# A change to a kernel

A Trainium2 kernel in raw Bass. Each change is traced through the code before it is run; then its result is given, and at the end why.

## The inputs

The reference program's inputs, by name, type and shape:

~~~text
x: float32 [64, 128, 128]
ctx_768: float32 [64, 77, 96]
L0_xattn_w_q: float32 [128, 1024]
L0_xattn_w_kv: float32 [96, 2048]
L0_xattn_w_out: float32 [1024, 128]
L0_xattn_b_out: float32 [128]
L0_ffn_router_w: float32 [8, 128]
L0_ffn_w1: float32 [8, 176, 128]
L0_ffn_w2: float32 [8, 128, 176]
L0_ffn_w3: float32 [8, 176, 128]
L0_ffn_sw1: float32 [176, 128]
L0_ffn_sw2: float32 [128, 176]
L0_ffn_sw3: float32 [176, 128]
~~~

## The kernel

This version passes the check below. Parts that the changes do not touch are left out, as marked.

~~~python
import numpy as np
import concourse.bass as bass
from concourse import mybir
from contextlib import ExitStack
NB, NQ, D = 64, 128, 128
NK, DC = 77, 96
H, DH = 16, 64
E, I = 8, 176
GB = 4
HK = H * NK
KR = 96
IC = I - 128
# ... lines 13 to 33 left out
NTHR = max(PART) * NQ // GRAN
RING = 16
SCR = 8
K_RANK = 0
K_CAP = K_RANK + CB * E
K_THR = K_CAP + E
K_TRI = K_THR + NTHR
K_IOTA = K_TRI + E * E
NKC = K_IOTA + max(PGRAN)
ROUTED = [g // 2 for g in PGRAN]
NR = sum(ROUTED)
NS = NB // GB
# ... lines 46 to 52 stand in the diff
T_ALL = T_RK + CB * E
T_END = T_ALL + E
S_CHOOSE, S_PLACE, S_SCATTER = CB + 5, CB + 9, CB + 11
S_AMAX, S_W13 = 9, 12
def program(nc, x_d, ctx_d, wq_d, wk_d, wv_d, wo_d, bo_d, rw_d, w1_d, w3_d, w2_d,
            ident_d, kc_d, hc_d, zero_d, out_d):
    F, R, HF, U, I32 = (mybir.dt.float32, mybir.dt.float32r, mybir.dt.float16,
                        mybir.dt.uint32, mybir.dt.int32)
    ACT, ALU, AX = mybir.ActivationFunctionType, mybir.AluOpType, mybir.AxisListType
    ds = bass.ds
    stack = ExitStack()
    with stack:
# ... lines 65 to 73 left out
        X = sb("X", [128, NB, D])
        ctx_raw_t = sb("ctx_raw", [128, NB * NK])
        wv_hi = sb("wv_hi", [DC, H * DH], R)
        wv_lo = sb("wv_lo", [DC, H * DH], R)
        wo_hi = sb("wo_hi", [128, 8, D], HF)
        wo_lo = sb("wo_lo", [128, 8, D], HF)
        cg_hi = sb("cg_hi", [DC, GB * NK], R)
        cg_lo = sb("cg_lo", [DC, GB * NK], R)
        cv_hi = sb("cv_hi", [DC, 2, NK], R)
        cv_lo = sb("cv_lo", [DC, 2, NK], R)
        xln = sb("xln", [128, 2, D])
        x2f = sb("x2f", [128, 2, D])
        xTm = sb("xTm", [128, 2, T_END])
# ... lines 87 to 104 left out
        ident = sb("ident", [128, 128])
# ... lines 106 to 108 left out
        w13A = {(w, k): sb(f"w{w}A_{k}", [128, WE], HF) for w in (1, 3) for k in ("hi", "lo")}
        w13C = {k: sb(f"wC_{k}", [128, E + 1, 128], HF) for k in ("hi", "lo")}
# ... lines 111 to 114 left out
        low3 = sb("low3", [4, 2])
        sc = sb("sc", [128, 8])
        so = sb("so", [128, 5])
        fs = sb("fs", [128, 24])
# ... lines 119 to 135 left out
        with ExitStack() as phase_a:
            def early(name, shape, dt=F):
                return phase_a.enter_context(nc.sbuf_tensor(name, shape, dt))
            a_hi = early("a_hi", [128, H * D], R)
            a_lo = early("a_lo", [128, H * D], R)
            G = early("G", [128, 2 * GB, H, NK])
# ... lines 142 to 158 left out
        wide3 = prod[:, :, :, :].rearrange("p k b e -> p (k b e)")
        ctx_raw = ctx_raw_t[0:DC, :]
# ... lines 161 to 165 left out
        wv_raw = P_flat[0:DC, 0:H * DH]
        X_flat = X[:, :, :].rearrange("p b n -> p (b n)")
        wk_raw = X_flat[0:DH, XP[2] * D:XP[2] * D + H * DC]
# ... lines 169 to 175 left out
        SB = [bank(f"S{p}") for p in range(3)]
        QB = [bank(f"Q{p}") for p in range(2)]
        WB = [bank(f"W{p}") for p in range(3)]
        names = ("ld_x0 ld_x1 ld_x2 ld_x3 ld_ctx0 ld_ctx1 ld_ctx2 ld_qk0 ld_qk1 ld_wv ld_wo ld_w1 ld_w3 ld_id "
                 "ld_w2e ld_w2 ld_kc ld_hc zs zx0 zx1 zx2 st_out "
                 "amax_zero amax_done amax_all m_turn m_low m_wide m_pow scale_step wv_lo_done "
                 "wo_hi_done wo_lo_done a_mm a_hi_done a_lo_done wv_hi_done half_set ones_set pt_zero "
                 "amax_f_done amax_f_all f_step w13_scaled w13_hi_done w13_lo_done w2_done hC_zero "
                 "s_S s_V s_G s_O s_PT s_out s_xT turn_hi turn_lo "
                 "a_G a_Vhi a_exp a_PThi a_Ohi a_xT a_cg a_cv a_x2h p_cv "
                 "d_max d_sub d_Vlo d_rec d_On d_PTlo d_res d_bn d_aggr d_cg d_tab d_step d_gate d_posy "
# ... lines 187 to 190 left out
        names += [f"sc{k}_{r}" for k in range(2) for r in range(SCR)] + [f"xp{r}" for r in range(4)] + [f"ga{r}" for r in range(YR)]
        s = {n: sem(n) for n in names}
        FIRST, LAST = -GB, NB + 1
        P_END = [sum(PART[:p + 1]) // CB - 1 for p in range(NP)]
        P_START = [0] + [c + 1 for c in P_END[:-1]]
        TAB_SLOT = [CB * c + S_PLACE + 2 - (2 if c == NCH - 1 else 0) for c in P_END]
        TAB_PIECES = 12
        TAB_AT = []
        for first in TAB_SLOT:
            first = max(first, TAB_AT[-1][-1] + 1 if TAB_AT else 0)
            TAB_AT.append([t for t in range(first, NB + 6 * CB) if t % CB in (1, 2, 3, 4) or t > NB][:TAB_PIECES])
        TAIL = max(NB + S_SCATTER, TAB_AT[-1][-1] + 1)
        ORDER = list(range(P_START[-1] * CB // GB, NS)) + list(range(P_START[-1] * CB // GB))
        def on(t, lo, hi):
            return lo <= t < hi
        def wait(eng, name, value):
# ... lines 207 to 219 stand in the diff
                eng.wait_ge(s["ld_x0" if b < XP[1] else "ld_x1"], 16)
            else:
                eng.wait_ge(s[f"ld_x{2 + k % 2}"], 16 * (k // 2 + 1))
        SOONER = 2
        PLACE_AT = {CB * c + S_PLACE - (SOONER if c == NCH - 1 else 0): c for c in range(NCH)}
        CHOOSE_AT = {}
        for c in range(NCH):
            for k in range(4):
                CHOOSE_AT.setdefault(CB * c + S_CHOOSE + (k // 2 if c == NCH - 1 else k), []).append((c, k))
        def turns(t):
            return on(t + 1, 0, NB), on(t - 4, 0, NB), on(t - 5, 0, NB), t in PLACE_AT
        def turn_count(t):
            return sum(any(turns(u)) for u in range(-1, t + 1))
        def turn_cols(t):
            x, x2, lg, pre = turns(t)
            lo = 0 if x else T_X2 if x2 else T_LG if lg else T_RK
            return lo, (T_END if pre else T_RK if lg else T_LG if x2 else T_X2)
        def scattered(eng, b):
            for k in range(2):
                wait(eng, f"sc{k}_{b % SCR}", 16 * (b // SCR + 1))
# ... lines 240 to 252 left out
        Y_TWO = LAST_TURN - LAST
        def y_bank(m):
            return QB[1] if m > Y_TWO and m % 2 else WB[2]
# ... lines 256 to 277 left out
        def _(sp):
            for k, (lo, hi) in enumerate(((0, 4), (4, H))):
                sp.dma_start(wk_raw[:, lo * DC:hi * DC], wk_d[:, lo * DC:hi * DC]).then_inc(s[f"ld_qk{k}"], 16)
                sp.dma_start(wq_raw[:, lo * D:hi * D], wq_d[:, lo * D:hi * D]).then_inc(s[f"ld_qk{k}"], 16)
            for k, (lo, hi) in enumerate(CP):
                sp.dma_start(ctx_raw[:, lo * NK:hi * NK], ctx_d[:, lo * NK:hi * NK]).then_inc(s[f"ld_ctx{k}"], 16)
                if k == 0:
                    sp.dma_start(wv_raw, wv_d).then_inc(s["ld_wv"], 16)
                    sp.dma_start(X[:, 0:XP[1], :], x_d[:, 0:XP[1], :]).then_inc(s["ld_x0"], 16)
                    sp.dma_start(ident[:, :], ident_d).then_inc(s["ld_id"], 16)
# ... lines 288 to 291 left out
            sp.dma_start(X[:, XP[1]:XP[2], :], x_d[:, XP[1]:XP[2], :]).then_inc(s["ld_x1"], 16)
# ... lines 293 to 298 left out
            def turn_heads(t):
                wait(sp, "s_out", t - 1)
                for name, half_, to, of in (("turn_hi", "a_Ohi", OT_hi, O_hi), ("turn_lo", "p_Olo", OT_lo, O_lo)):
                    sp.wait_ge(s[half_], 2 * t)
                    sp.dma_start(to[:, :, :], of[:, :], transpose=True).then_inc(s[name], 16)
# ... lines 304 to 308 left out
            def load_x(k):
# ... lines 310 to 317 left out
                sp.dma_start(X[:, lo:hi, :], x_d[:, lo:hi, :]).then_inc(s[f"ld_x{2 + k % 2}"], 16)
            EDGE_SLOTS = 4
            def clear_edges(t):
                for p in range(NP):
                    i = t - TAB_AT[p][8] - 2
                    if not on(i, 0, EDGE_SLOTS):
# ... lines 324 to 363 left out
            def store_out(i):
# ... lines 365 to 367 left out
                sp.dma_start(out_d[:, k * GB:(k + 1) * GB, :], X[:, k * GB:(k + 1) * GB, :]).then_inc(s["st_out"], 16)
            for t in range(1, LAST + 1):
                if t in (10, 12, 14, 16)[:NP]:
                    sp.dma_start(xs_d[(t - 10) // 2][E * CAP:E * CAP + E * GRAN, :], zero_d).then_inc(s["zs"], 16)
                if on(t, 1, NB + 1):
                    turn_heads(t)
                if on(t - 4, 0, NB):
# ... lines 375 to 378 left out
                if on(t, NB - GB, NB - GB + 3):
# ... lines 380 to 384 left out
                if on(t, NB - GB + 2, LAST):
                    load_rows(t - NB + GB - 1)
            for n in range(NI + LAG + 2):
                if on(n - LAG - 1, 0, NR):
# ... lines 389 to 391 left out
                if n > 0:
                    clear_edges(LAST + n)
                if on(LAST + n - 8, LAST - 3, NB):
                    store_rows(LAST + n - 8)
# ... lines 396 to 399 left out
        def _(pool):
# ... lines 401 to 416 left out
            def members(c):
                pool.wait_ge(s["d_pick"], c + 1)
                if c > 0:
                    pool.wait_ge(s["s_xT"], turn_count(CB * (c - 1) + S_PLACE))
                pool.tensor_tensor(mh[:, :, :], pk[:, 0, :, :], pk[:, 1, :, :], ALU.add).then_inc(s["p_M"], 1)
            def place(c, t):
                now = xTm[:, (t + 1) % 2, :]
                at = kc[:, K_CAP:K_CAP + E] if c in P_START else base[:, c, :]
                pool.wait_ge(s["a_xT"], turn_count(t))
                step(pool.tensor_tensor(posx[:, :, :], now[:, T_RK:T_ALL].rearrange("p (b e) -> p b e", e=E),
                                        at.unsqueeze(1).broadcast_to([128, CB, E]), ALU.add))
                pool.tensor_tensor(base[:, c + 1, :], now[:, T_ALL:T_END], at, ALU.add).then_inc(s["p_base"], 1)
# ... lines 429 to 437 left out
            def index(of, b, k):
                col = k * CB + b % CB
                return bass.IndirectOffsetOnAxis(ap=of[:, b // CB, col:col + 1], axis=0)
            def scatter(b, k):
                pool.indirect_dma_start(out=xs_d[batch_part(b)][:, :], out_offset=index(pos, b, k), in_=x2cat[:, b % RING, :],
                                        in_offset=None).then_inc(s[f"sc{k}_{b % SCR}"], 16)
            def scatters(t):
                b = t - S_SCATTER
                if on(b, 0, NB):
                    pool.wait_ge(s["p_pos"], b // CB + 1)
                    pool.wait_ge(s["p_x2lo"], b + 1)
                    if t > LAST:
# ... lines 450 to 453 left out
            def x2_rows(t):
                b = t - 4
                pool.wait_ge(s["p_rstd"], t + 2)
                pool.wait_ge(s["d_res"], b + 1)
                if b >= 2:
                    pool.wait_ge(s["s_xT"], turn_count(t - 2))
                    pool.wait_ge(s["a_x2h"], b - 1)
                k = (t - 1) % 2
                pool.tensor_scalar(x2f[:, b % 2, :], X[:, b, :], mv[:, k, 1, 0:1], rstd[:, k, 1:2],
# ... lines 463 to 474 left out
            def logits_out(t):
                b = t - 5
                pool.wait_ge(s["a_xT"], turn_count(t))
# ... lines 478 to 486 left out
            def context_low(t):
                pool.wait_ge(s["a_cg"], (t + 8) // GB)
                pool.tensor_tensor(cg_lo[:, :], ctx_raw[:, (t + 4) * NK:(t + 4 + GB) * NK], cg_hi[:, :].bitcast(F),
                                   ALU.subtract).then_inc(s["p_cg"], 1)
            def slot(t):
                if t in PLACE_AT:
                    members(PLACE_AT[t])
                if on(t, -1, NB - 1):
# ... lines 495 to 497 left out
                    wait(pool, "s_xT", turn_count(t - 2))
                    pool.tensor_scalar(xln[:, (t + 1) % 2, :], X[:, t + 1, :], mv[:, k, 0, 0:1], rstd[:, k, 0:1],
                                       ALU.subtract, ALU.mult).then_inc(s["p_xln"], 1)
                    wait(pool, "a_cv", t + 2)
                    pool.tensor_tensor(cv_lo[:, (t + 1) % 2, :], ctx_raw[:, (t + 1) * NK:(t + 2) * NK],
                                       cv_hi[:, (t + 1) % 2, :].bitcast(F), ALU.subtract).then_inc(s["p_cv"], 1)
                if on(t - 4, 0, NB):
                    x2_rows(t)
                if on(t, 1, NB + 1):
# ... lines 507 to 509 left out
                    wait(pool, "d_res", t - 2)
                    pool.tensor_tensor(xb[:, (t + 1) % 2, :], X[:, t - 1, :], bo[:, :], ALU.add).then_inc(s["p_xb"], 1)
                if on(t, 1, NB + 1):
                    O_low(t)
                if on(t + 1, 0, NB - GB) and t % GB == GB - 1:
                    context_low(t + 1)
                scatters(t)
                if on(t - 4, 0, NB):
                    x2_low(t)
                if on(t, -2, NB + 3):
                    spread(t)
                if on(t - 5, 0, NB):
# ... lines 522 to 526 left out
                if on(t, S_W13 + 2, S_W13 + 6):
# ... lines 528 to 531 left out
                        pool.tensor_tensor(w13A[w, "lo"][:, :], raw[:, 0:WE], w13A[w, "hi"][:, :],
                                           ALU.subtract).then_inc(s["w13_lo_done"], 1)
                    else:
                        at = slice(0, CG) if w == 1 else slice(CG, 2 * CG)
                        pool.tensor_tensor(w13C["lo"][:, :, at], raw[:, WE:].rearrange("p (e n) -> p e n", n=CG),
                                           w13C["hi"][:, :, at], ALU.subtract).then_inc(s["w13_lo_done"], 1)
            for t in range(FIRST, LAST + 1):
# ... lines 539 to 542 left out
                if t == LAST:
# ... lines 544 to 559 left out
            for t in range(LAST + 1, TAIL + 1):
# ... lines 561 to 579 left out
        def _(act):
            def context_high(t):
                act.wait_ge(s["ld_ctx0" if t == FIRST else "ld_ctx1"], 16)
                if t == 0:
                    act.wait_ge(s["ld_ctx2"], 16)
                wait(act, "s_G", 4 * (t + 4))
                act.activation(cg_hi[:, :], ctx_raw[:, ds((t + 4) * NK, GB * NK)], ACT.Copy).then_inc(s["a_cg"], 1)
            for q in range(4):
                act.wait_ge(s["a_mm"], q + 1)
                act.activation(a_hi[0:DC, q * 512:(q + 1) * 512], [*SB, QB[0]][q][0:DC, :], ACT.Copy,
                               scale=DH ** -0.5 / SX).then_inc(s["a_hi_done"], 1)
                if q == 1:
                    context_high(FIRST)
            act.wait_ge(s["ld_wv"], 16)
            act.activation(wv_hi[:, :], wv_raw, ACT.Copy).then_inc(s["wv_hi_done"], 1)
            def turn_out(t):
                lo, hi = turn_cols(t)
                act.wait_ge(s["s_xT"], turn_count(t))
# ... lines 598 to 601 left out
                if hi == T_END:
                    wait(act, "p_base", PLACE_AT[t])
                act.activation(xTm[:, (t + 1) % 2, lo:hi], x_bank(t)[:, lo:hi], ACT.Copy).then_inc(s["a_xT"], 1)
# ... lines 605 to 611 left out
            def slot(t):
                j = t % GB
                if on(t, -1, NB - 1):
                    wait(act, "s_V", 2 * t)
                    act.activation(cv_hi[:, (j + 1) % 2, :], ctx_raw[:, ds((t + 1) * NK, NK)], ACT.Copy).then_inc(s["a_cv"], 1)
                def v_high(k):
# ... lines 618 to 620 left out
                    if t == 0:
                        act.wait_ge(s["scale_step"], 3)
                    act.activation(v_hi[0:NK, j % 2, 8 * k:8 * k + 8, 0:DH],
                                   WB[k][0:NK, :].rearrange("p (h n) -> p h n", h=8), ACT.Copy,
                                   scale=sc[0:NK, 6:7]).then_inc(s["a_Vhi"], 1)
                def exps(p):
                    lo, hi = SP[p]
                    wait(act, "d_sub", 3 * t + p + 1)
                    act.activation(P[:, j % 2, lo * NK:hi * NK], P[:, j % 2, lo * NK:hi * NK], ACT.Exp).then_inc(s["a_exp"], 1)
                def g_out(k):
                    wait(act, "s_G", 4 * (t + 4) + k + 1)
                    if k == 0 and j == 0:
# ... lines 633 to 639 stand in the diff
                    if c == 0:
                        wait(act, "s_O", 3 * (t - 1))
                        if t in (0, 1):
                            act.wait_ge(s["pt_zero"], 2)
                    act.activation(pt_hi[0:NK, j % 2, c * 512:(c + 1) * 512], QB[q_bank(j, c)][0:NK, :],
                                   ACT.Copy).then_inc(s["a_PThi"], 1)
                def O_high(k):
                    wait(act, "d_On", 3 * (t - 1) + k + 2)
                    wait(act, "turn_hi", 16 * (t - 1))
                    wait(act, "p_Olo", 2 * (t - 2) + k + 1)
                    half_ = slice(k * 512, (k + 1) * 512)
                    act.activation(O_hi[:, half_], O[:, (t + 1) % 2, half_], ACT.Copy).then_inc(s["a_Ohi"], 1)
                now, gon, old = on(t, 0, NB), on(t, FIRST, NB - GB), on(t, 1, NB + 1)
                if now:
                    v_high(0); v_high(1); exps(0); exps(1)
                if gon:
                    g_out(0)
                if now:
                    exps(2)
                if now:
                    pt_high(0)
                if gon:
                    g_out(1)
                if now:
                    pt_high(1)
                if gon:
                    g_out(2)
                if old:
# ... lines 668 to 681 stand in the diff
                                   scale=so[:, 3:4]).then_inc(s["wo_hi_done"], 1)
                if t in (S_W13, S_W13 + 2):
                    act.wait_ge(s["f_step"], 4)
                    raw, k = (w1_raw, 0) if t == S_W13 else (w3_raw, 1)
                    act.activation(raw, raw, ACT.Copy, scale=fs[:, 8 + k:9 + k]).then_inc(s["w13_scaled"], 1)
                if on(t, S_W13 + 1, S_W13 + 5):
                    w = 1 if t < S_W13 + 3 else 3
                    raw = w1_raw if w == 1 else w3_raw
                    act.wait_ge(s["w13_scaled"], 1 if w == 1 else 2)
                    if t in (S_W13 + 1, S_W13 + 3):
                        act.activation(w13A[w, "hi"][:, :], raw[:, 0:WE], ACT.Copy).then_inc(s["w13_hi_done"], 1)
# ... lines 693 to 696 left out
                if t == NB - 1:
                    act.wait_ge(s["ld_w2"], 48)
                    wait(act, "s_G", 4 * NB)
                    act.activation(w2[:, :], w2_raw[:, :], ACT.Copy, scale=fs[:, 10:11]).then_inc(s["w2_done"], 1)
            for t in range(FIRST, LAST):
                slot(t)
            def gate_C(n):
                wait(act, "f_C", n + 1)
                wait(act, "e_hC", n - 1)
                act.activation(siluC[0:IC, n % 2, :], WB[1][0:IC, :], ACT.Silu, scale=fs[0:IC, 11:12]).then_inc(s["g_sC"], 1)
            def gate_A(n):
                wait(act, "f_A", n + 1)
                wait(act, "e_hA", n - 1)
                act.activation(siluA[:, n % 2, :], SB[n % 2][:, :], ACT.Silu, scale=fs[:, 11:12]).then_inc(s["g_sA"], 1)
# ... lines 711 to 715 left out
            for n in range(NI + LAG + 2):
                if on(n - LAG - 1, 0, NR):
# ... lines 718 to 721 left out
                if LAST + n <= TAIL:
                    slot(LAST + n)
        @block.vector
        def _(dve):
            def first_context_low():
                dve.wait_ge(s["a_cg"], 1)
                dve.tensor_tensor(cg_lo[:, :], ctx_raw[:, 0:GB * NK], cg_hi[:, :].bitcast(F), ALU.subtract).then_inc(s["d_cg"], 1)
            def largest_of(k):
                dve.wait_ge(s["ld_wv" if k == 3 else f"ld_ctx{k}"], 16)
                if k == 3:
                    out, data = am3[0:DC, 1:2], wv_raw
                else:
                    out, data = amax[0:DC, k:k + 1], ctx_raw[:, CP[k][0] * NK:CP[k][1] * NK]
                dve.tensor_reduce(out, data, AX.X, ALU.max, apply_absolute_value=True).then_inc(s["amax_done"], 1)
            for q in range(4):
                dve.wait_ge(s["a_hi_done"], q + 1)
                dve.scalar_tensor_tensor(a_lo[0:DC, q * 512:(q + 1) * 512], [*SB, QB[0]][q][0:DC, :], DH ** -0.5 / SX,
                                         a_hi[0:DC, q * 512:(q + 1) * 512].bitcast(F), ALU.mult,
# ... lines 740 to 742 left out
                    largest_of(0)
                if q == 1:
                    first_context_low()
                if q == 2:
                    largest_of(3)
            def largest_set():
                largest_of(1)
                dve.wait_ge(s["ld_wo"], 16)
                dve.tensor_reduce(am3[:, 2:3], wo_raw, AX.X, ALU.max, apply_absolute_value=True).then_inc(s["amax_done"], 1)
                largest_of(2)
                dve.wait_ge(s["amax_done"], 5)
                dve.tensor_reduce(am3[0:DC, 0:1], amax[0:DC, 0:3], AX.X, ALU.max).then_inc(s["amax_all"], 1)
            def powers(n):
                dve.wait_ge(s["m_turn"], n)
                dve.tensor_reduce(low3[0:3, 0:1], WB[2][0:3, T_AMAX:T_AMAX + 128], AX.X, ALU.max).then_inc(s["m_low"], 1)
                dve.wait_ge(s["m_low"], 2 * n - 1)
                dve.tensor_scalar(low3[0:3, 1:2], low3[0:3, 0:1], TINY, None, ALU.max).then_inc(s["m_low"], 1)
                dve.wait_ge(s["m_low"], 2 * n)
                dve.tensor_scalar(wide3[0:3, :].bitcast(U), low3[0:3, 1:2].bitcast(U).broadcast_to([3, 128]), 0x7F800000, None,
                                  ALU.bitwise_and).then_inc(s["m_wide"], 1)
            def scales():
                dve.wait_ge(s["m_pow"], 1)
                dve.tensor_copy(sc[:, 0:3], WB[2][:, T_POW:T_POW + 3]).then_inc(s["scale_step"], 1)
                dve.wait_ge(s["scale_step"], 1)
                dve.reciprocal(sc[:, 3:6], sc[:, 0:3]).then_inc(s["scale_step"], 1)
                dve.wait_ge(s["scale_step"], 2)
                dve.tensor_scalar(sc[:, 6:7], sc[:, 3:4], sc[:, 4:5], VBOOST, ALU.mult, ALU.mult).then_inc(s["scale_step"], 1)
                dve.tensor_scalar(sc[:, 7:8], sc[:, 0:1], sc[:, 1:2], 1.0 / VBOOST, ALU.mult, ALU.mult).then_inc(s["scale_step"], 1)
                dve.wait_ge(s["scale_step"], 4)
                dve.tensor_scalar(so[:, 4:5], sc[:, 2:3], sc[:, 7:8], 1.0 / WBOOST, ALU.mult, ALU.mult).then_inc(s["scale_step"], 1)
                dve.tensor_scalar(so[:, 3:4], sc[:, 5:6], WBOOST, None, ALU.mult).then_inc(s["scale_step"], 1)
                dve.wait_ge(s["scale_step"], 6)
            def ffn_largest(k):
                name, data = (("ld_w2e", w2_early), ("ld_w1", w1_raw), ("ld_w3", w3_raw))[k // 3]
                group, third = (2, 0, 1)[k // 3], data.shape[1] // 3
                dve.wait_ge(s[name], 16)
                dve.tensor_reduce(amax_f[:, group, k % 3:k % 3 + 1], data[:, k % 3 * third:(k % 3 + 1) * third], AX.X, ALU.max,
                                  apply_absolute_value=True).then_inc(s["amax_f_done"], 1)
                if k == 8:
                    dve.wait_ge(s["amax_f_done"], 9)
                    dve.tensor_reduce(am3_f[:, 0:3], amax_f[:, :, :], AX.X, ALU.max).then_inc(s["amax_f_all"], 1)
            def ffn_scales():
                dve.wait_ge(s["m_pow"], 2)
                dve.tensor_copy(fs[:, 0:3], WB[2][:, T_POW:T_POW + 3]).then_inc(s["f_step"], 1)
                dve.wait_ge(s["f_step"], 1)
                dve.reciprocal(fs[:, 4:7], fs[:, 0:3]).then_inc(s["f_step"], 1)
                dve.tensor_scalar(fs[:, 11:12], fs[:, 0:1], 1.0 / (WBOOST * SX), None, ALU.mult).then_inc(s["f_step"], 1)
                dve.wait_ge(s["f_step"], 3)
                dve.tensor_scalar(fs[:, 8:11], fs[:, 4:7], WBOOST, None, ALU.mult).then_inc(s["f_step"], 1)
                dve.tensor_scalar(fs[:, 12:13], fs[:, 4:5], 0.5 / (WBOOST * SX), None, ALU.mult).then_inc(s["f_step"], 1)
                dve.tensor_scalar(fs[:, 13:14], fs[:, 0:1], fs[:, 1:2], 2.0 / WBOOST, ALU.mult, ALU.mult).then_inc(s["f_step"], 1)
                dve.wait_ge(s["f_step"], 6)
                dve.tensor_scalar(fs[:, 14:15], fs[:, 13:14], fs[:, 2:3], None, ALU.mult).then_inc(s["f_step"], 1)
                dve.tensor_scalar(fs[:, 15:16], fs[:, 13:14], fs[:, 2:3], 1.0 / SX, ALU.mult, ALU.mult).then_inc(s["f_step"], 1)
                dve.wait_ge(s["f_step"], 8)
# ... lines 798 to 803 stand in the diff
                one, two = t + 2 < NB, t >= 3
                wait(dve, "d_aggr", t + 2)
                wait(dve, "p_rstd", t + 1)
                if one:
                    x_loaded(dve, t + 2)
                    last = dve.bn_stats(bn[:, 0, :], X[:, t + 2, :])
                if two:
                    wait(dve, "d_res", t - 2)
                    last = dve.bn_stats(bn[:, 1, :], X[:, t - 3, :])
                last.then_inc(s["d_bn"], 1)
                dve.wait_ge(s["d_bn"], t + 3)
# ... lines 815 to 826 left out
            def best_of(of, c, k):
                top_k = best[:, c, k * CB:(k + 1) * CB]
                step(dve.tensor_reduce(top_k, of, AX.X, ALU.max))
                step(dve.tensor_tensor(eqs[:, :, :], of, top_k.unsqueeze(2).broadcast_to([128, CB, E]), ALU.is_equal))
                step(dve.tensor_tensor(eqs[:, :, :], eqs[:, :, :],
                                       kc[:, K_RANK:K_RANK + CB * E].rearrange("p (b e) -> p b e", e=E), ALU.mult))
            def first_of_ties(k):
                step(dve.tensor_reduce(top_rank[:, :], eqs[:, :, :], AX.X, ALU.max))
                return dve.tensor_tensor(pk[:, k, :, :], eqs[:, :, :], top_rank[:, :].unsqueeze(2).broadcast_to([128, CB, E]),
                                         ALU.is_equal)
            def choose(c, piece):
# ... lines 838 to 849 left out
                if piece == 3:
                    first_of_ties(1).then_inc(s["d_pick"], 1)
                    dve.tensor_scalar(best[:, c, :], best[:, c, :], fs[:, 15:16], None, ALU.mult).then_inc(s["d_gate"], 1)
            def tables(p, piece):
# ... lines 854 to 874 left out
                if piece == 1:
                    step(dve.tensor_reduce(n, over, AX.X, ALU.add))
                    step(dve.tensor_tensor(below, n.unsqueeze(1).broadcast_to([128, E, E]),
                                           k[:, K_TRI:K_TRI + E * E].rearrange("p (e j) -> p e j", e=E), ALU.mult))
                if piece == 2:
                    step(dve.tensor_reduce(cum, below, AX.X, ALU.add))
                    step(dve.tensor_tensor(past, cums, iota.unsqueeze(2).broadcast_to([1, g, E]), ALU.is_le))
                if piece == 3:
                    step(dve.tensor_reduce(e_i, past, AX.X, ALU.add))
                    step(dve.tensor_tensor(past, past, cums, ALU.mult))
                if piece == 4:
                    step(dve.tensor_reduce(low_i, past, AX.X, ALU.max))
# ... lines 887 to 905 left out
                if piece == 11:
                    step(dve.tensor_reduce(f[:, 0:wide], shift, AX.X, ALU.add))
                    dve.tensor_tensor(pos_y[:, lo:hi, :].rearrange("p c i -> p (c i)"), flat, f[:, 0:wide], ALU.add).then_inc(s["d_posy"], 1)
            def slot(t):
                j = t % GB
                def piece_max(p):
                    lo, hi = SP[p]
                    wait(dve, "s_S", 3 * t + p + 1)
                    dve.tensor_reduce(top[:, j % 2, lo:hi], SB[p][:, 0:(hi - lo) * NK].rearrange("p (h k) -> p h k", k=NK),
                                      AX.X, ALU.max).then_inc(s["d_max"], 1)
                def piece_sub(p):
                    lo, hi = SP[p]
                    wait(dve, "d_max", 3 * t + p + 1)
                    if p == 0:
                        wait(dve, "s_PT", 4 * (t - 1))
                        if t in (0, 1):
                            dve.wait_ge(s["wv_lo_done"], 1)
                    dve.tensor_tensor(P[:, j % 2, lo * NK:hi * NK].rearrange("p (h k) -> p h k", k=NK),
                                      SB[p][:, 0:(hi - lo) * NK].rearrange("p (h k) -> p h k", k=NK),
                                      top[:, j % 2, lo:hi].unsqueeze(2).broadcast_to([128, hi - lo, NK]),
                                      ALU.subtract).then_inc(s["d_sub"], 1)
                def v_low(k):
                    wait(dve, "a_Vhi", 2 * t + k + 1)
                    dve.scalar_tensor_tensor(v_lo[0:NK, j % 2, 8 * k:8 * k + 8, 0:DH],
                                             WB[k][0:NK, :].rearrange("p (h n) -> p h n", h=8), sc[0:NK, 6:7],
                                             v_hi[0:NK, j % 2, 8 * k:8 * k + 8, 0:DH], ALU.mult, ALU.subtract).then_inc(s["d_Vlo"], 1)
                def piece(p):
                    lo, hi = OP[p]
                    return SB[p][:, 0:(hi - lo) * (DH + 1)].rearrange("p (h n) -> p h n", n=DH + 1)
                def sums(p):
                    lo, hi = OP[p]
                    wait(dve, "s_O", 3 * (t - 1) + p + 1)
                    dve.reciprocal(rec[:, (j + 1) % 2, lo:hi].unsqueeze(2), piece(p)[:, :, DH:DH + 1]).then_inc(s["d_rec"], 1)
                def normed(p):
                    lo, hi = OP[p]
                    wait(dve, "d_rec", 3 * (t - 1) + p + 1)
                    wait(dve, "p_Olo", 2 * (t - 2))
                    dve.tensor_tensor(O[:, (j + 1) % 2, lo * DH:hi * DH].rearrange("p (h n) -> p h n", n=DH),
                                      piece(p)[:, :, 0:DH],
                                      rec[:, (j + 1) % 2, lo:hi].unsqueeze(2).broadcast_to([128, hi - lo, DH]),
                                      ALU.mult).then_inc(s["d_On"], 1)
                def pt_low(c):
# ... lines 948 to 959 stand in the diff
                    sums(0); sums(1); normed(0); sums(2); normed(1); normed(2)
                for c, k in CHOOSE_AT.get(t, []):
                    choose(c, k)
                for p in range(NP):
                    if t in TAB_AT[p]:
                        tables(p, TAB_AT[p].index(t))
                if on(t, 0, NB):
                    pt_low(0); pt_low(1)
                if on(t, -2, LAST + 1):
                    moments(t)
                if t == -1:
# ... lines 971 to 978 left out
                if on(t, 2, S_AMAX + 1):
                    ffn_largest(t - 1)
                if t == S_AMAX + 1:
                    powers(2)
                if t == S_AMAX + 2:
                    ffn_scales()
                if on(t, 0, NB):
                    pt_low(2); pt_low(3)
            for t in range(FIRST, LAST):
                slot(t)
            dve.wait_ge(s["s_O"], 3 * NB)
            def turned(n):
                wait(dve, "f_T", n + 1)
                wait(dve, "f_B", n - 1)
                dve.tensor_copy(xT[:, n % 2, :, :].rearrange("p k n -> p (k n)"), QB[0][:, :].bitcast(HF)).then_inc(s["e_T"], 1)
            def hidden_C(n):
# ... lines 995 to 999 left out
                dve.scalar_tensor_tensor(hC[0:IC, n % HR, :], WB[1][CG:CG + IC, :], fs[CG:CG + IC, 12:13], siluC[0:IC, n % 2, :],
                                         ALU.mult, ALU.mult).then_inc(s["e_hC"], 1)
            def hidden_A(n):
# ... lines 1003 to 1005 left out
                dve.scalar_tensor_tensor(hA[:, n % HR, :], (SB[2], WB[0])[n % 2][:, :], fs[:, 12:13], siluA[:, n % 2, :],
                                         ALU.mult, ALU.mult).then_inc(s["e_hA"], 1)
            def X4(q):
                return X[:, q * GB:(q + 1) * GB, :].rearrange("p b n -> p (b n)")
            def shared_add(i):
# ... lines 1011 to 1013 left out
                dve.scalar_tensor_tensor(X4(q), y_bank(NR + i)[:, :], fs[:, 14:15], X4(q), ALU.mult, ALU.add).then_inc(s["e_X"], 1)
            def add_gathered(u):
# ... lines 1016 to 1022 left out
                else:
                    gathered(dve, u)
                    dve.wait_ge(s["d_gate"], q * GB // CB + 1)
                    for i in range(GB):
                        b, col = q * GB + i, u % 2 * CB + (q * GB + i) % CB
                        last = dve.scalar_tensor_tensor(X[:, b, :], Yr[:, u % YR, i * D:(i + 1) * D], best[:, b // CB, col:col + 1],
                                                        X[:, b, :], ALU.mult, ALU.add)
                last.then_inc(s["e_add"], 1)
            residual(LAST - 1)
            turned(0)
            for n in range(max(NI + LAG + 2, n_end)):
                if n + 1 < NR:
                    turned(n + 1)
                if n == 1:
                    moments(LAST + 1)
                if on(n - LAG - 1, NR, NI):
# ... lines 1039 to 1045 left out
                if LAST + n <= TAIL:
                    slot(LAST + n)
                if n == 0:
                    residual(LAST)
        @block.tensor
        def _(pe):
            for q in range(4):
                pe.wait_ge(s["ld_qk0" if q == 0 else "ld_qk1"], 32)
                for i in range(4):
                    h = 4 * q + i
                    last = pe.matmul([*SB, QB[0]][q][0:DC, i * D:(i + 1) * D], wk_raw[:, h * DC:(h + 1) * DC],
                                     wq_raw[:, h * D:(h + 1) * D], start=True, stop=True)
                last.then_inc(s["a_mm"], 1)
            def three(out, w_hi, w_lo, m_hi, m_lo):
                pe.matmul(out, w_hi, m_hi, start=True, stop=False)
                pe.matmul(out, w_hi, m_lo, start=False, stop=False)
                return pe.matmul(out, w_lo, m_hi, start=False, stop=True)
            def project(t):
                if on(t, FIRST, NB - GB):
                    wait(pe, "a_G", 4 * (t + 4) + 1)
                wait(pe, "d_res", t - 2)
                if t == 2:
                    pe.wait_ge(s["wo_lo_done"], 1)
                wait(pe, "turn_hi", 16 * (t - 1))
                wait(pe, "turn_lo", 16 * (t - 1))
                for c in range(8):
                    pe.matmul(WB[2][:, 0:D], OT_hi[:, c, :], wo_hi[:, c, :], start=(c == 0), stop=False)
                    pe.matmul(WB[2][:, 0:D], OT_hi[:, c, :], wo_lo[:, c, :], start=False, stop=False)
                    last = pe.matmul(WB[2][:, 0:D], OT_lo[:, c, :], wo_hi[:, c, :], start=False, stop=(c == 7))
                last.then_inc(s["s_out"], 1)
# ... lines 1076 to 1083 stand in the diff
                    wait(pe, "p_xln", t + 2)
                    if t == -1:
                        pe.wait_ge(s["ld_id"], 48)
                    last = pe.transpose(to[:, 0:NQ], xln[:, (t + 1) % 2, :], ident[:, :])
                if x2:
                    wait(pe, "p_x2f", t - 3)
                    last = pe.transpose(to[:, T_X2:T_LG], x2f[:, t % 2, :], ident[:, :])
                if lg:
                    wait(pe, "a_xT", turn_count(t - 1))
                    last = pe.matmul(to[:, T_LG:T_RK], xTm[:, t % 2, T_X2:T_LG], rw[:, :], start=True, stop=True)
                if pre:
                    c = PLACE_AT[t]
                    if c == 0:
                        pe.wait_ge(s["ld_hc"], 16)
                    wait(pe, "p_M", c + 1)
                    flat = mh[:, :, :].rearrange("p b e -> p (b e)")
                    pe.matmul(to[:, T_RK:T_ALL], tri_h, flat, start=True, stop=False)
                    for i in range(1, CB):
                        pe.matmul(to[:, T_RK + i * E:T_ALL], one_h, flat[:, 0:(CB - i) * E], start=False, stop=(i == CB - 1))
                    for i in range(CB):
                        last = pe.matmul(to[:, T_ALL:T_END], one_h, mh[:, i, :], start=(i == 0), stop=(i == CB - 1))
# ... lines 1105 to 1123 stand in the diff
                                  start=True, stop=True).then_inc(s["s_S"], 1)
                def values(k):
                    wait(pe, "p_cv", t + 1)
                    if k == 0:
                        wait(pe, "a_G", 4 * (t + 4) if on(t, FIRST, NB - GB) else 4 * NB)
                        if t >= NB - GB:
                            wait(pe, "d_Vlo", 2 * t)
                    if t == 0:
                        pe.wait_ge(s["wv_lo_done"], 1)
                        pe.wait_ge(s["a_G"], 16)
                    cols = slice(k * 512, (k + 1) * 512)
                    three(WB[k][0:NK, :], cv_hi[:, j % 2, :], cv_lo[:, j % 2, :], wv_hi[:, cols],
                          wv_lo[:, cols]).then_inc(s["s_V"], 1)
                def g_piece(k):
                    if k == 0:
                        pe.wait_ge(s["d_cg"], 1)
                        wait(pe, "p_cg", t // GB + 1)
                        wait(pe, "d_res", t - 2)
                        wait(pe, "a_G", 4 * (t + 3) + 1)
                        if t == 0:
                            pe.wait_ge(s["scale_step"], 1)
                        if t < 0:
                            pe.wait_ge(s["a_lo_done"], t - FIRST + 1)
                    elif k < 3:
                        if on(t, 0, NB):
                            wait(pe, "d_Vlo", 2 * t + k)
                        else:
                            wait(pe, "a_G", 4 * (t + 3) + k + 1)
                    elif t < 0:
                        pe.wait_ge(s["a_lo_done"], 4)
                        wait(pe, "a_G", 4 * (t + 2))
# ... lines 1155 to 1161 stand in the diff
                    b = (j + 1) % 2
                    if on(t, 0, NB):
                        wait(pe, "d_sub", 3 * t + p + 1)
                    else:
                        wait(pe, "d_On", 3 * (t - 2) + p + 1)
                    if p == 0:
                        wait(pe, "d_PTlo", 4 * t)
                        wait(pe, "d_Vlo", 2 * t)
                        if t == 1:
                            pe.wait_ge(s["ones_set"], 2)
                    for i, h in enumerate(range(lo, hi)):
                        out = SB[p][:, i * (DH + 1):(i + 1) * (DH + 1)]
                        ph, pl = (w[0:KR, b, h * NQ:(h + 1) * NQ] for w in (pt_hi, pt_lo))
                        pe.matmul(out, ph, v_hi[:, b, h, :], start=True, stop=False)
                        pe.matmul(out, ph, v_lo[:, b, h, :], start=False, stop=False)
                        last = pe.matmul(out, pl, v_hi[:, b, h, :], start=False, stop=True)
# ... lines 1178 to 1187 stand in the diff
                                            P[:, j % 2, h * NK:(h + 1) * NK], ident[:, :])
                    last.then_inc(s["s_PT"], 1)
                now, gon, old = on(t, 0, NB), on(t, FIRST, NB - GB), on(t, 1, NB + 1)
                if now:
                    scores(); values(0); values(1)
                if gon:
                    g_piece(0)
                if old:
                    pv(0); pv(1); pv(2)
                if now:
                    p_turn(0)
                if gon:
                    g_piece(1)
                if now:
                    p_turn(1)
                if gon:
                    g_piece(2)
                if on(t, 2, LAST):
# ... lines 1206 to 1223 stand in the diff
                rows_loaded(pe, n)
                if n == 0:
                    pe.wait_ge(s["d_PTlo"], 4 * NB)
                wait(pe, "e_T", n)
                to = QB[0][:, :].bitcast(HF)
                for k in range(2):
                    for i in range(GB):
                        last = pe.transpose(to[:, k * NT + i * NQ:k * NT + (i + 1) * NQ], rows_in(n)[:, i, k * D:(k + 1) * D], hid_h)
                last.then_inc(s["f_T"], 1)
            def pieces(n):
                if n >= NR:
# ... lines 1235 to 1243 left out
            def up(to, w_hi, w_lo, n, pieces_n):
                x = xT[:, n % 2, :, :] if n < NR else turned_in(n)
                for lo, size, at in pieces_n:
                    x_hi, x_lo = x[:, 0, lo:lo + size], x[:, 1, lo:lo + size]
                    last = three(to[:, lo:lo + size], w_hi[:, ds(at, 128)], w_lo[:, ds(at, 128)], x_hi, x_lo)
                return last
            def up_C(n, pieces_n):
# ... lines 1251 to 1259 left out
                up(WB[1], wC["hi"], wC["lo"], n, pieces_n).then_inc(s["f_C"], 1)
            def up_A(n, pieces_n):
# ... lines 1262 to 1264 left out
                up(SB[n % 2], w13A[1, "hi"], w13A[1, "lo"], n, pieces_n).then_inc(s["f_A"], 1)
            def up_B(n, pieces_n):
                wait(pe, "e_hA", n - 1)
                up((SB[2], WB[0])[n % 2], w13A[3, "hi"], w13A[3, "lo"], n, pieces_n).then_inc(s["f_B"], 1)
            def down(m, pieces_m):
                if m == 0:
                    pe.wait_ge(s["d_res"], NB)
                    pe.wait_ge(s["w2_done"], 1)
                if m == Y_TWO + 1:
                    pe.wait_ge(s["a_xT"], turn_count(LAST_TURN))
# ... lines 1275 to 1289 left out
            for n in range(NI + LAG):
# ... lines 1291 to 1296 left out
                if n == 0:
                    project(LAST)
                if n < LAG and any(turns(LAST + n)):
                    turn(LAST + n)
# ... lines 1301 to 1304 left out
                if n >= LAG and any(turns(LAST + n)):
                    turn(LAST + n)
def kernel(x, ctx_768, L0_xattn_w_q, L0_xattn_w_kv, L0_xattn_w_out, L0_xattn_b_out, L0_ffn_router_w,
# ... lines 1308 to 1331 left out
    arrays = {
        "x": x.transpose(1, 0, 2),
        "ctxT": ctx.transpose(2, 0, 1).reshape(DC, NB * NK),
        "wqT": wq.reshape(D, H, DH).transpose(2, 1, 0).reshape(DH, H * D),
        "wkT": wkv[:, :inner].reshape(DC, H, DH).transpose(2, 1, 0).reshape(DH, H * DC),
# ... lines 1337 to 1343 left out
        "ident": np.eye(128, dtype=f), "kc": kc,
# ... lines 1345 to 1354 left out
~~~

## The check

Each version is built for the chip and then run in the instruction-level simulator with its race detector on. The run must end, and the outputs must be finite and agree with the reference within bounds. A version can fail by a data race, a semaphore race, a deadlock, NaN or inf, wrong values, a read of memory that it has not written, or a refusal by the build. The simulator fills memory that was never written with NaN and refuses most reads of bytes that still belong to an earlier tile.

## Change 1, to the kernel above

~~~diff
--- before.py
+++ after.py
@@ -46,7 +46,8 @@
 NI = NR + NS
 WE = (E + 1) * 128
 LAG = 2
-T_AMAX, T_POW = 320, 456
+T_AMAX, T_POW = 320, 500
+T_AT = 128
 T_X2 = 128
 T_LG = T_X2 + 128
 T_RK = T_LG + E
@@ -207,13 +208,14 @@
             if value > 0:
                 eng.wait_ge(s[name], value)
         def q_bank(j, c):
-            return (5 * j + (0, 1, 3, 4)[c]) % 2
+            return c % 2
         def g_bank(t, k):
             if t < 0 and k == 3:
-                return SB[(t - FIRST) % 3]
-            return WB[(2, 0, 1, 0)[k]]
+                return SB[(t - FIRST) % 3][:, 0:GB * NK]
+            lo = (T_AT, 0, 0, 0)[k]
+            return WB[(2, 0, 1, 0)[k]][:, lo:lo + GB * NK]
         def x_bank(t):
-            return QB[(5 * t + 2) % 2] if t < NB else QB[1]
+            return WB[2][:, T_AT:T_AT + T_END] if t < NB else QB[1]
         def x_loaded(eng, b):
             k = max([k for k in range(len(X_AT)) if XQ[k] <= b], default=None)
             if k is None:
@@ -633,7 +635,7 @@
                         wait(act, "s_S", 3 * t)
                     half_ = (t // GB + 1) % 2
                     act.activation(G[:, half_ * GB:half_ * GB + GB, 4 * j + k, :],
-                                   g_bank(t, k)[:, 0:GB * NK].rearrange("p (b n) -> p b n", b=GB),
+                                   g_bank(t, k).rearrange("p (b n) -> p b n", b=GB),
                                    ACT.Copy).then_inc(s["a_G"], 1)
                 def pt_high(c):
                     wait(act, "s_PT", 4 * t + c + 1)
@@ -668,14 +670,16 @@
                     O_high(0); O_high(1)
                 if any(turns(t)):
                     turn_out(t)
+                if now:
+                    pt_high(2)
                 if on(t - 4, 0, NB):
                     x2_high(t)
+                if now:
+                    pt_high(3)
+                if on(t + 1, FIRST, NB - GB) and j == GB - 1:
+                    context_high(t + 1)
                 if gon:
                     g_out(3)
-                if on(t + 1, FIRST, NB - GB) and j == GB - 1:
-                    context_high(t + 1)
-                if now:
-                    pt_high(2); pt_high(3)
                 if t == 0:
                     act.wait_ge(s["scale_step"], 6)
                     act.activation(wo_hi[:, :, :], wo_raw.rearrange("p (c n) -> p c n", c=8), ACT.Copy,
@@ -798,6 +802,8 @@
             def residual(t):
                 wait(dve, "s_out", t - 1)
                 wait(dve, "p_xb", t - 1)
+                if t < NB:
+                    wait(dve, "a_xT", turn_count(t))
                 dve.scalar_tensor_tensor(X[:, t - 2, :], WB[2][:, 0:D], so[:, 4:5], xb[:, t % 2, :], ALU.mult,
                                          ALU.add).then_inc(s["d_res"], 1)
             def moments(t):
@@ -948,12 +954,14 @@
                     wait(dve, "a_PThi", 4 * t + c + 1)
                     dve.tensor_tensor(pt_lo[0:NK, j % 2, c * 512:(c + 1) * 512], QB[q_bank(j, c)][0:NK, :],
                                       pt_hi[0:NK, j % 2, c * 512:(c + 1) * 512], ALU.subtract).then_inc(s["d_PTlo"], 1)
-                if on(t, 3, LAST):
-                    residual(t - 1)
                 if t == 0:
                     scales()
                 if on(t, 0, NB):
-                    piece_max(0); piece_max(1); piece_sub(0); piece_max(2); piece_sub(1); piece_sub(2)
+                    piece_max(0); piece_max(1); piece_sub(0)
+                if on(t, 3, LAST):
+                    residual(t - 1)
+                if on(t, 0, NB):
+                    piece_max(2); piece_sub(1); piece_sub(2)
                 if on(t, 0, NB):
                     v_low(0); v_low(1)
                 if on(t, 1, NB + 1):
@@ -1076,8 +1084,10 @@
             def turn(t):
                 x, x2, lg, pre = turns(t)
                 to = x_bank(t)
-                if t <= NB:
-                    wait(pe, "d_PTlo", min(4 * t + 1, 4 * NB))
+                if t < 2:
+                    wait(pe, "a_G", 4 * (t + 4) + 1)
+                if t == NB:
+                    wait(pe, "d_PTlo", 4 * NB)
                 if t > 62:
                     wait(pe, "a_xT", turn_count(t - 1))
                 if x:
@@ -1105,19 +1115,19 @@
                 last.then_inc(s["s_xT"], 1)
             def amax_turn(n, of, ready):
                 pe.wait_ge(s[ready], 1)
-                if n == 1:
-                    pe.wait_ge(s["a_G"], 4 * (GB - 1) + 1)
+                wait(pe, "a_xT", turn_count(-1 if n == 1 else S_AMAX + 1))
                 pe.transpose(WB[2][0:3, T_AMAX:T_AMAX + 128], of[:, 0:3], ident[:, :]).then_inc(s["m_turn"], 1)
             def amax_spread(n):
                 pe.wait_ge(s["m_wide"], n)
+                wait(pe, "a_xT", turn_count(-1 if n == 1 else S_AMAX + 2))
                 pe.matmul(WB[2][:, T_POW:T_POW + 3], wide3[0:3, :], ident[0:3, 0:3], start=True, stop=True).then_inc(s["m_pow"], 1)
             def slot(t):
                 j = t % GB
                 def scores():
                     wait(pe, "a_xT", t + 1)
-                    wait(pe, "a_G", 4 * (t - j) + 16)
                     half_ = (t // GB) % 2
                     for p, (lo, hi) in enumerate(SP):
+                        wait(pe, "a_G", 4 * (t - j) + (16 if t == 0 else hi))
                         wait(pe, "d_On", 3 * (t - 2) + p + 1)
                         pe.matmul(SB[p][:, 0:(hi - lo) * NK], xTm[:, j % 2, 0:NQ],
                                   G_flat[:, ds((half_ * GB + j) * HK + lo * NK, (hi - lo) * NK)],
@@ -1155,7 +1165,7 @@
                     else:
                         wait(pe, "a_G", 4 * (t + 4) + 2)
                     h = 4 * j + k
-                    three(g_bank(t, k)[:, 0:GB * NK], a_hi[0:DC, h * D:(h + 1) * D], a_lo[0:DC, h * D:(h + 1) * D],
+                    three(g_bank(t, k), a_hi[0:DC, h * D:(h + 1) * D], a_lo[0:DC, h * D:(h + 1) * D],
                           cg_hi[:, :], cg_lo[:, :]).then_inc(s["s_G"], 1)
                 def pv(p):
                     lo, hi = OP[p]
@@ -1178,10 +1188,7 @@
                     last.then_inc(s["s_O"], 1)
                 def p_turn(c):
                     wait(pe, "a_exp", 3 * t + (1, 2, 2, 3)[c])
-                    if c < 3:
-                        wait(pe, "d_PTlo", 4 * t + (-1, 0, 2)[c])
-                    else:
-                        wait(pe, "a_xT", turn_count(t))
+                    wait(pe, "d_PTlo", 4 * t + (-1, 0, 1, 2)[c])
                     for i in range(4):
                         h = 4 * c + i
                         last = pe.transpose(QB[q_bank(j, c)][0:NK, i * NQ:(i + 1) * NQ],
@@ -1206,18 +1213,18 @@
                     project(t)
                 if any(turns(t)):
                     turn(t)
+                if now:
+                    p_turn(2); p_turn(3)
                 if t == -1:
                     amax_turn(1, am3, "amax_all")
+                if gon:
+                    g_piece(3)
+                if t == -1:
+                    amax_spread(1)
                 if t == S_AMAX + 1:
                     amax_turn(2, am3_f, "amax_f_all")
                 if t == S_AMAX + 2:
                     amax_spread(2)
-                if gon:
-                    g_piece(3)
-                if t == -1:
-                    amax_spread(1)
-                if now:
-                    p_turn(2); p_turn(3)
             for t in range(FIRST, LAST):
                 slot(t)
             def rows_turn(n):
~~~

### Trace

1. The hunks, in order.
 - Constants: `T_POW` goes 456 to 500, and `T_AT = 128` is new.
 - `q_bank` becomes `c % 2`. `g_bank` returns slices, with piece 0 at WB[2] columns 128:436. `x_bank` moves to WB[2] from column 128 for t < 64.
 - ACT `g_out` drops its slice.
 - ACT tail order becomes turn_out, pt_high(2), x2_high, pt_high(3), context_high, g_out(3).
 - `residual` gains an `a_xT` wait for t < NB.
 - DVE `residual(t - 1)` moves after `piece_sub(0)`.
 - PE `turn` changes its bank waits.
 - The amax helpers wait on `a_xT`, and `scores` waits on `a_G` per piece.
 - `g_piece` drops its slice.
 - `p_turn` waits on d_PTlo 4t + (-1, 0, 1, 2).
 - PE tail order changes.

2. Widths. With E = 8, T_LG = 256, T_RK = 264 and T_END = 272 + 8·CB. The line defining CB is left out. RING = 16 must hold a row written at slot b+4 until the scatter at b+CB+11, an age of CB+7; `t % CB in (1, 2, 3, 4)` needs CB above 4. CB = 8 fits, giving T_END = 336. The turn region is then 128:464, power columns are 500:503, G piece 0 is 128:436 and projection is 0:128. All lie inside one 512-column fp32 bank. The slices are fp32 operands legal for the same engines.

3. Shared bits. Does a `start=True` in WB[2] destroy an open accumulation? The Trainium skill's PSUM page says it clears bits over the whole bank in the quadrants written, not data. PE issues g_piece(0), project and turn as complete groups in sequence. Inside turn, x, x2 and lg are single complete instructions; the T_RK group finishes before the T_ALL group starts. Finished data remains intact.

4. WB[2], first trips. At t=-1, turn(-1) waits a_G 4·3+1 = 13, so g_out(0) of that slot has read. amax_turn(1) waits a_xT 1. amax_spread(1) waits m_wide 1, after DVE's reads in powers. At t=0 g_piece(0) waits scale_step 1, the completed copy of power columns, and scores waited a_xT 1. turn(0) waits a_G 17; turn(1) waits a_G 21. The exact powers(1) call is left out, but its printed helper gives this ordering.

5. WB[2], middle trip t=20. scores waits a_xT 21 = turn_count(19), so ACT has finished turn 19. g_piece(0) waits d_res 18. residual(2) makes d_res 1, so 18 is residual(19), the read of projection 19. project(20) waits a_G 97, which is g_out(0) of slot 20. Then turn(20) follows on PE. Could residual(20) read the bank while turn(20) writes or ACT reads it? Its new wait is a_xT turn_count(20) = 22, which closes both collisions.

6. WB[2], last trips. For t=60..63 no G exists; project's d_res and scores' a_xT cover prior readers. At t=64 scores is absent. Can project(64) run over turn_out(63)? It waits d_res 62, namely residual(63), and residual(63) first waits a_xT turn_count(63). That removed direct wait is therefore replaced transitively. turn(64) uses QB[1] and waits d_PTlo 256. residual(64) needs no turn wait because that turn is in QB[1]. project(65) waits d_res 63 = residual(64).

7. Second amax. Slot 10 order is turn, p_turn(2), p_turn(3), g_piece(3), amax_turn(2), the latter waiting a_xT 12. powers(2) precedes residual(10) on DVE. g_piece(0) in slot 11 waits d_res 9, residual(10), so powers has read. amax_spread(2) waits a_xT 13 and m_wide 2; ffn_scales reads before residual(11), and slot 12's g_piece(0) waits d_res 10. Each DVE read of WB[2] in powers and ffn_scales is also followed by a wait for its own completion semaphore.

8. Does powers(2) deadlock, since pt_low(2) and pt_low(3) come later? PE needs only d_PTlo 4·10+1 and +2 for p_turn(2) and p_turn(3), supplied by pt_low(0) and pt_low(1), before powers. g_piece(3) needs a_G 58, g_out(1), earlier in ACT's slot. In slot 11, ffn_scales has the same shape. No cycle appears.

9. QB rotation. c=0 follows the previous pt_low(2), count 4t-1; c=1 follows pt_low(3), count 4t; c=2 follows pt_low(0), 4t+1; c=3 follows pt_low(1), 4t+2. Each is the last reader of its bank, and pt_low itself waits `a_PThi`. At t=0 QB[0]'s prologue readers ended before g_piece(3)'s a_lo_done 4. At t=63 the counts are 251, 252, 253 and 254. The former x transpose no longer occupies either bank.

10. G reads. For group start t0, head h is counted by 4·t0+h+1, so waiting 4·t0+hi covers heads below hi. t=0 retains 16, protecting SB banks still holding negative-slot pieces. At t=4, a partial wait can let scores start before g_out(3) of slot 3. values(0) then waits a_G 32, which protects WB[0]; at t=60 and later it waits 256. G overwrite still waits s_S 3t at a group start.

11. ACT order. context_high(0) waits s_G 16, supplied by PE g_piece(3) of slot -1, which needs a_G 4, not g_out(3). At t=3, context_high(4) waits s_G 32; g_piece(3) needs a_G 30, already made by g_out(1). The next cg_lo writer waits a_cg, so PE's old cg reads are ordered. pt_high(2) and pt_high(3) need transposes placed before g_piece(3). x2_high's body is left out; printed Pool x2_rows needs d_res t-3 and earlier turns, not the moved pieces.

12. DVE order. residual(t-1) now needs the first two score pieces of slot t. Their waits are for a_xT t+1, earlier d_On and G from slot t-2 or earlier; none needs d_res t-2. The residual's turn wait leads to slot t-1 and choose work no later than t-2. moments' d_res t-2 is supplied just ahead. g_piece(0) waits after scores, so PE does not block scores. No loop forms.

13. The riskiest new access is projection 64 over turn 63's WB[2] copy, closed by d_res 62 through `wait(dve, "a_xT", turn_count(t))`. The left-out guards in turn_out and x2_high remain unseen, but no printed line opens a fault. The forecast is a pass.

Verdict before the run: it passes the check (chance of passing: 85 in 100).

### Result

The version passed the check. It also gave the right result on a Trainium2 chip.

## Why change 1 passed

A near version failed with a data race:

~~~text
PsumBankConflict: PSUM bank conflict (core 0): PE WRITE(S0) and the earlier Activation READ(S0) both use PSUM bank 0, partitions 0-31, and nothing orders them: the earlier instruction is Activation instruction #25 and engine PE is only synchronized with Activation instructions through #23.
Prior Instruction I-5942 : ACT Activation wait:S[s_G]>=16 out=[dt.float32@G_set+1155:[[9856, 128], [1232, 4], [1, 77]]] in=[dt.float32@S0_set:[[512, 128], [1, 308]], 0, 1, 0] func=ActivationFunctionType.Copy  update:S[a_G]++1
[cut]
~~~

From that version to this one (the hunks that bear on the fault; 9 others are left out):

~~~diff
--- before.py
+++ after.py
@@ -1122,5 +1128,5 @@
                     half_ = (t // GB) % 2
                     for p, (lo, hi) in enumerate(SP):
-                        wait(pe, "a_G", 4 * (t - j) + hi)
+                        wait(pe, "a_G", 4 * (t - j) + (16 if t == 0 else hi))
                         wait(pe, "d_On", 3 * (t - 2) + p + 1)
                         pe.matmul(SB[p][:, 0:(hi - lo) * NK], xTm[:, j % 2, 0:NQ],
~~~

The easiest place to break is slot 0. In negative slots `g_bank` sends piece 3 to `SB[(t - FIRST) % 3]`, so slots -4 to -1 use S0, S1, S2 and S0 again. Slot -1's `g_out(3)` reads S0 and makes `a_G` 16. The base waited for `4 * (t - j) + 16` before any score. Change 1 waits only for the heads read, except that `(16 if t == 0 else hi)` keeps 16 at t = 0.

The near version had `4 * (t - j) + hi` there as well. Its message names PE WRITE(S0) against an Activation READ(S0) that waits `s_G` >= 16. The output offset 1155 is 15·77, head 15, which is `g_out(3)` of slot -1. The PE write is likely `scores` of slot 0, piece 0: the message prints no PE instruction. A wait for heads below `hi` orders the G data, not the release of S0.

From t = 0 on, piece 3 lands in WB[0], and `values(0)` waits for `a_G` `4 * (t + 4)`, 32 at t = 4. The short wait is therefore safe later. The deciding rule is the checker's message, which matches the Trainium skill's PSUM page: two engines on one bank and quadrant must be ordered. Removing only this exception from the final version was not run.

The trace in hindsight. The forecast was right. Step 10 decided it: "t=0 retains 16, protecting SB banks still holding negative-slot pieces", and it also closed WB[0] with 32 at t = 4 and 256 from t = 60. Step 13 ranked projection 64 as riskiest; the near run broke at S0 instead.

Recounted: 13, 17, 21 in step 4; 18, 97, 22 in step 5; 58 in step 8; 251 to 254 in step 9; 30 and 32 in step 11.

Step 2 inferred CB = 8 from a left-out line, and steps 4 and 11 leaned on unseen calls or bodies. The pass settles in the simulator the doubts about `turn_out` and `x2_high`; the correct chip result is reported separately.

To carry over. When a wait is narrowed to the data an instruction reads, check whether the old count also freed the PSUM bank that the instruction overwrites, especially in the first trip where the prologue places pieces in other banks.
